# A change to a kernel

A Trainium2 kernel in raw Bass. Each change is traced through the code before it is run; then its result is given, and at the end why.

## The inputs

The reference program's inputs, by name, type and shape:

~~~text
x: float32 [6250, 128]
src: int32 [100000]
dst: int32 [100000]
edge_attr_16: float32 [100000, 16]
L0_gnn_Wk: float32 [128, 128]
L0_gnn_bk: float32 [128]
L0_gnn_Wq: float32 [128, 128]
L0_gnn_bq: float32 [128]
L0_gnn_Wv: float32 [128, 128]
L0_gnn_bv: float32 [128]
L0_gnn_Wa: float32 [128, 128]
L0_gnn_ba: float32 [128]
L0_gnn_rel_att: float32 [8, 16, 16]
L0_gnn_rel_msg: float32 [8, 16, 16]
L0_gnn_rel_pri: float32 [8]
L0_gnn_skip: float32 [1]
L1_gnn_We: float32 [16, 128]
L1_gnn_be: float32 [128]
L1_gnn_W1: float32 [4, 128, 128]
L1_gnn_b1: float32 [4, 128]
L1_gnn_W2: float32 [4, 128, 128]
L1_gnn_b2: float32 [4, 128]
L1_gnn_gamma: float32 [4, 128]
L1_gnn_beta: float32 [4, 128]
L2_gnn_W1: float32 [128, 128]
L2_gnn_b1: float32 [128]
L2_gnn_W2: float32 [128, 128]
L2_gnn_b2: float32 [128]
L3_gnn_W: float32 [128, 128]
L3_gnn_W_self: float32 [128, 128]
~~~

## The kernel

This version passes the check below. Parts that the changes do not touch are left out, as marked.

~~~python
from contextlib import ExitStack
import itertools
import numpy as np
import concourse.bass as bass
from concourse import mybir
def build_program(nc, t, out):
    f32, i32 = mybir.dt.float32, mybir.dt.int32
    ALU, ACT, AX = mybir.AluOpType, mybir.ActivationFunctionType, mybir.AxisListType
    ds = bass.ds
    P = 128
    N, D = t["x"].shape
    E, ED = t["edge_attr_16"].shape
    LAYERS = t["L1_gnn_W1"].shape[0]
    HEADS, DK = t["L0_gnn_rel_att"].shape[:2]
    J = 4
    CHUNK = J * P
    CHUNKS = -(-E // CHUNK)
    EP = CHUNKS * CHUNK
    WINDOWS = -(-N // P)
    NP = WINDOWS * P
    PAD_DST = NP - 1
    assert PAD_DST >= N
    STEPS = CHUNKS + WINDOWS - 1
    LAST = STEPS
    assert STEPS % 2 == 0 and CHUNKS % 4 == 0 and WINDOWS % 2 == 1
    RING = 7
    GROUP = 7
    assert CHUNKS % RING == 0 and WINDOWS % GROUP == 0
    FLAT = EP // P
    FH = J * HEADS
    AGGW = D + HEADS + 1
    COLS = D + HEADS + 1
    EPS = 1e-5
    FLOOR = -1.5e38
    CHUNK_, SLOT_, WIN_, GROUP_, END_ = (0, 255), (8, 7), (11, 63), (17, 7), (20, 1)
    UNROLL = 4
    BEFORE = 1
    ROWS = 2 * UNROLL
    assert LAST % UNROLL == 0 and GROUP >= UNROLL
    assert CHUNKS <= 255 and RING <= 7 and WINDOWS < 63 and WINDOWS // GROUP < 8
    assert LAST + ROWS <= 2 * P
    HALVES = ((0, 4), (4, 7))
    assert HALVES[-1][1] == GROUP
    N_ONEHOT = LAST + 2
    N_STEP = LAST + 1
    N_AGG = LAST
    ctx = ExitStack()
    with ctx:
        def sb(name, shape, dt=f32):
            return ctx.enter_context(nc.sbuf_tensor(name, shape, dt))
        def pb(name, shape, dt=f32):
            return ctx.enter_context(nc.psum_tensor(name, shape, dt))
        def sem(name):
            return ctx.enter_context(nc.semaphore(name))
        def dram(name, shape, dt=f32):
            return nc.dram_tensor(name, shape, dt).ap()
# ... lines 57 to 81 left out
        gates = q_res[:, :, :].rearrange("p w d -> p (w d)")[:, 0:RING * J * D]\
            .rearrange("p (s j d) -> p s j d", s=RING, j=J)
        assert D == P
        onehots = sb("onehots", [P, 4, J, P])
        onehot, msg = onehots[:, 0:2], onehots[:, 2:4]
# ... lines 87 to 89 left out
        GROUP_WORDS = GROUP * D
# ... lines 91 to 123 left out
        edge_nb = sb("edge_nb", [P, 2])
        iota_f = sb("iota_f", [P, P])
        ident = sb("ident", [P, P])
        node_id = sb("node_id", [P, WINDOWS + 1])
# ... lines 128 to 150 left out
        group_stats = sb("group_stats", [P, GROUP, 6])
        group_mv = sb("group_mv", [P, GROUP, 2])
        group_root = sb("group_root", [P, 3, GROUP])
        zero_col = sb("zero_col", [P, 1])
        root_all = sb("root_all", [P, 2, WINDOWS])
        rden = sb("rden", [P, GROUP, HEADS])
        kv_out = gate[:, :, 0:2, :].rearrange("p u j d -> p u (j d)")
        w_in = onehot[:, 0, 0:2, :]
        w_in_t = onehot[:, 0, 2:4, :]
        b_col = sb("b_col", [P, 2])
        b_mat = onehot[:, 1, 0:2, :]
        rel = onehot[:, 1, 2:4, :]
        pri = sb("pri", [P, HEADS])
        w_out = sb("w_out", [P, D])
        b_out = sb("b_out", [P, D])
        alpha = sb("alpha", [P, 2])
        w_edge = sb("w_edge", [P, J, D])
        w1 = sb("w1", [P, D])
        w2 = sb("w2", [P, D])
        b1_col = sb("b1_col", [P, 1])
        b2_row = sb("b2_row", [P, 3, D])
        w_conv = sb("w_conv", [P, 4, D])
        b_conv = sb("b_conv", [P, 2, D])
        zeros = sb("zeros", [P, (EP - E) * ED // P])
        ends = sb("ends", [P, 2, HEADS])
        chain_in = sb("chain_in", [HEADS, 2, P])
        chain_g = sb("chain_g", [HEADS, P])
        chain_c = sb("chain_c", [HEADS, P])
        carry = sb("carry", [P, HEADS])
        ps_seg = [pb("ps_seg0", [P, 512]), pb("ps_seg1", [P, 512])]
        ps_big = [pb("ps_big0", [P, 512]), pb("ps_big1", [P, 512])]
        ps_t = [pb("ps_t0", [P, 512]), pb("ps_t1", [P, 512])]
        ps_mm = [pb("ps_mm0", [P, 512]), pb("ps_mm1", [P, 512])]
        dst_loaded = sem("dst_loaded")
        consts_made = sem("consts_made")
        padded = sem("padded")
        padded_stored = sem("padded_stored")
        dst_ch_loaded = sem("dst_ch_loaded")
        lasts_loaded = sem("lasts_loaded")
        lasts_made = sem("lasts_made")
        lasts_spread = sem("lasts_spread")
        table_made = sem("table_made")
        table_stored = sem("table_stored")
        steps_loaded = sem("steps_loaded")
        cleared = sem("cleared")
        params_loaded = sem("params_loaded")
        x_loaded = sem("x_loaded")
        w_turned = sem("w_turned")
        w_copied = sem("w_copied")
        w_fused = sem("w_fused")
        w_ready = sem("w_ready")
        alpha_made = sem("alpha_made")
        vec = sem("vec")
        stats_made = sem("stats_made")
        att_chain = sem("att_chain")
        group_chain = [sem(f"group_chain{i}") for i in range(5)]
        residual_chain = sem("residual_chain")
        ln_ready = sem("ln_ready")
        h0_ready = sem("h0_ready")
        h0_turned = sem("h0_turned")
        h0t_ready = sem("h0t_ready")
        qkv_ready = sem("qkv_ready")
        qkv_kept = sem("qkv_kept")
        h0_kept = sem("h0_kept")
        table_cleared = sem("table_cleared")
        attr_padded = sem("attr_padded")
        kv_stored = [sem("kv_stored0"), sem("kv_stored1")]
# ... lines 218 to 239 left out
        onehot_ready = sem("onehot_ready")
# ... lines 241 to 255 left out
        node_turned = sem("node_turned")
# ... lines 257 to 280 left out
        CONV_PASS = L1_PASS + LAYERS
        LIN_PASS = CONV_PASS + 2
        sum_no = lambda k: k - 1
        onehot_no = lambda k, s: k * N_ONEHOT + s + (1 if isinstance(k, int) and k <= 1 else 2)
        GROUPS = WINDOWS // GROUP
        def wait_alone(eng, name, semaphore, value):
            eng.wait_ge(semaphore, value).then_inc(waits_alone[name], 1)
        def one_before(value, count):
            return nc.s_assert_within(value - 1, 0, count - 2, skip_runtime_bounds_check_because="it is inside an If of value != 0")
        class Chain:
            def __init__(self, eng, semaphore, base=0):
                self.eng, self.sem, self.base, self.n = eng, semaphore, base, 0
            def __call__(self, ins, alone=False):
                ins.then_inc(self.sem, 1)
                self.n += 1
                if alone:
                    wait_alone(self.eng, "dve", self.sem, self.base + self.n)
                else:
                    self.eng.wait_ge(self.sem, self.base + self.n)
        load_no = itertools.count()
        class StepRow:
            def __init__(self, rows, at):
                self.rows, self.at = rows, at
            def get(self, field, most, step=0):
                shift, mask = field
                value = (self.rows[self.at + step] >> shift) & mask
                return nc.s_assert_within(value, 0, most, skip_runtime_bounds_check_because="the table holds no more")
            def ends(self, step):
                return (self.rows[self.at + step] >> END_[0]) != 0
        def each_step(eng, name, body, after=None, buffers=2, behind=None):
            def load_rows(first):
                regs = [eng.alloc_register(f"{name}_row{i}_{next(load_no)}") for i in range(ROWS)]
                eng.load(regs, steps[0:1, ds(first, ROWS)])
                return [eng.snap(r, donate=True) for r in regs], regs
            rows_, regs = load_rows(0)
            body(0, 0, 0, StepRow(rows_, BEFORE))
            for r in regs:
                eng.free_register(r)
            with engine_loop(eng, 0, LAST // UNROLL) as i:
# ... lines 320 to 328 left out
                for r in regs:
                    eng.free_register(r)
        def engine_loop(eng, first, end):
            return eng.Fori(first, end)
        def each_window(eng, body):
            body(0, 0, 0)
            body(1, 1, 0)
            with engine_loop(eng, 1, WINDOWS // 2) as i:
                body(i * 2, 0, i)
                body(i * 2 + 1, 1, i)
            body(WINDOWS - 1, 0, WINDOWS // 2)
        def each_chunk(eng, slots, body):
            for r in range(slots):
                body(r, r, 0)
            with engine_loop(eng, 1, CHUNKS // slots - 1) as g:
                for r in range(slots):
                    body(g * slots + r, r, g)
            for r in range(slots):
                body(CHUNKS - slots + r, r, CHUNKS // slots - 1)
        def is_first(s):
            return isinstance(s, int) and s == 0
        def if_unsorted(eng, name):
            eng.wait_ge(order_known, 1)
            flag = eng.alloc_register(f"{name}_unsorted")
            eng.load([flag], unsorted[0:1, 0:1])
            return eng.If(eng.snap(flag, min_val=0, max_val=EP) != 0)
        ATTR_SPLIT = next(q for q in range(128, 0, -1) if E % q == 0 and q % 16 == 0) if E % 16 == 0 else 1
        full = (E // FLAT)
        rest = E - full * FLAT
        def loads_once():
            row = lambda a: a.partition_broadcast(P)
            col = lambda a: a.rearrange("(n a) -> n a", a=1)
            L = [
# ... lines 362 to 375 left out
            for j in range(J):
                L.append((w_edge[ED * j:ED * j + ED, j, :], t["L1_gnn_We"]))
                L.append((w_edge[J * ED:J * ED + 1, j, :],
                          t["L1_gnn_be"].rearrange("(a n) -> a n", a=1)))
            return L
        ctx.enter_context(nc.allow_non_contiguous_dma(reason="columns of at most 196 elements, a few times"))
        block = ctx.enter_context(nc.Block())
        @block.sync
        def _(sp):
# ... lines 385 to 434 left out
            def store_kv(w, u, turn):
                wait_alone(sp, "sp", qkv_kept, w + 1)
                sp.dma_start(kv_d[ds(w * P, P), :], kv_out[:, u, :]).then_inc(kv_stored[u], 16)
# ... lines 438 to 443 left out
            def chunk_pass(k, kind, read_sem, read_base, table=0, also=None):
# ... lines 445 to 449 left out
                def load_idx(c, r):
                    sp.dma_start(idx[:, r, :], idx_by_chunk[ds(table, 1), ds(c, 1)].rearrange("t c p j -> p (t c j)"))\
                        .then_inc(idx_loaded[r], 16)
                def give(c, r):
                    if gathers:
                        sp.sem_inc(slot_free, 1)
                    if kind == "scores":
                        sp.dma_start(dst_rows[:, r, :], dst_by_chunk[ds(c, 1), 0, :].broadcast_to([P, CHUNK]))\
                            .then_inc(dst_row_landed[r], 16)
                    if kind == "edges":
                        sp.dma_start(gates[:, r, :, :], gate_d[ds(c, 1)].rearrange("c p (j d) -> p (c j) d", d=D))\
                            .then_inc(gates_landed[r], 16)
                    if kind == "values":
                        sp.dma_start(vals[:, r, :, 0:D], v_d[ds(c, 1)].rearrange("c p (j d) -> p (c j) d", d=D))\
                            .then_inc(values_landed[r], 16)
# ... lines 465 to 478 left out
                def body(c, r, turn):
                    left = CHUNKS - c if isinstance(c, int) and c >= CHUNKS - slots else CHUNKS
                    if gathers and left > slots - 1:
                        load_idx(c + slots - 1, (r + slots - 1) % slots)
                    if left > ahead:
                        if not (isinstance(c, int) and c < 2):
                            until = sp.value_load(free_at[0:1, ds(c - 2, 1)], min_val=0, max_val=LAST + 1)
# ... lines 486 to 488 left out
                        give(c + ahead, (r + ahead) % slots)
                    if kind == "scores" and left > 1:
                        sp.wait_ge(dst_row_landed[(r + 1) % slots], (turn + (2 if r == slots - 1 else 1)) * 16)
                        sp.sem_inc(dst_row_ready, 1)
# ... lines 493 to 519 left out
            def layer_loads(l):
                one = lambda a: a[ds(l, 1)]
                sp.dma_start(w1[:, :], one(t["L1_gnn_W1"]).rearrange("l a b -> (l a) b")).then_inc(layer_weights, 16)
                sp.dma_start(w2[:, :], one(t["L1_gnn_W2"]).rearrange("l a b -> (l a) b")).then_inc(layer_weights, 16)
                sp.dma_start(b1_col[:, :], one(t["L1_gnn_b1"]).rearrange("l a -> a l")).then_inc(layer_weights, 16)
                for n, name in enumerate(("L1_gnn_b2", "L1_gnn_gamma", "L1_gnn_beta")):
                    sp.dma_start(b2_row[:, n, :], one(t[name]).broadcast_to([P, D])).then_inc(layer_weights, 16)
# ... lines 527 to 535 left out
        def _(pool):
# ... lines 537 to 540 left out
            nc.gpsimd.memset(edge_nb[:, :], -1.0)
            nc.gpsimd.iota(iota_f[:, :], [[1, P]], base=0, channel_multiplier=0,
                           allow_small_or_imprecise_dtypes=True)
            nc.gpsimd.iota(node_id[:, :], [[P, WINDOWS + 1]], base=0, channel_multiplier=1,
# ... lines 545 to 577 left out
            def gather_pass(k, table):
                first = isinstance(k, int) and k == 0
                target = kv_rows if first else ring
                before = 0 if first else (k - 1) * (CHUNKS // RING)
                def body(c, r, turn):
                    pool.wait_ge(idx_loaded[r], (before + turn + 1) * 16)
                    wait_alone(pool, "pool", slot_free, before * RING + c + 1)
                    for j in range(J):
                        pool.indirect_dma_start(
                            target[:, r, j, :], None, table,
                            bass.IndirectOffsetOnAxis(ap=idx[:, r, j:j + 1], axis=0)).then_inc(rows_landed[r], 16)
                each_chunk(pool, RING, body)
            def keep_h(w, u, turn):
                pool.wait_ge(h0_ready, w + 1)
                nc.gpsimd.tensor_copy(h_res[:, ds(w, 1), :], node_u[:, u:u + 1, :]).then_inc(h0_kept, 1)
# ... lines 593 to 596 left out
            def weigh(c, r, turn):
                wait_alone(pool, "pool", values_landed[r], (turn + 1) * 16)
                nc.gpsimd.tensor_copy(vals[:, r, :, D:D + HEADS],
                                      score[:, ds(c, 1), :].rearrange("p c (j h) -> p (c j) h", h=HEADS))
                nc.gpsimd.tensor_tensor(
                    out=vals[:, r, :, 0:D].rearrange("p j (h d) -> p j h d", d=DK),
                    in0=vals[:, r, :, 0:D].rearrange("p j (h d) -> p j h d", d=DK),
                    in1=score[:, ds(c, 1), :].rearrange("p c (j h a) -> p (c j) h a", h=HEADS, a=1)
                        .to_broadcast([P, J, HEADS, DK]),
                    op=ALU.mult).then_inc(weighted, 1)
            each_chunk(pool, RING, weigh)
# ... lines 608 to 611 left out
            for n in range(3):
                gather_pass(CONV_PASS + n, tables)
        @block.tensor
        def _(pe):
            pe.sem_inc(node_turned, 1)
            pe.wait_ge(consts_made, 3)
            pe.wait_ge(order_counted, 1)
            nc.tensor.matmul(ps_mm[1][:, 0:1], ones_row[:, :], sort_small[:, 0:1], start=True, stop=True)\
                .then_inc(order_summed, 1)
            with if_unsorted(pe, "pe"):
                pe.wait_ge(sort_tri_made, 1)
                with pe.Fori(0, NP) as i:
                    wait_alone(pe, "pe", sort_counted, i + 1)
                    nc.tensor.matmul(ps_mm[1][:, 0:1], sort_tri, sort_run[:, FLAT - 1:FLAT], start=True, stop=True)
                    nc.tensor.matmul(ps_mm[1][:, 1:2], ones_row[:, :], sort_run[:, FLAT - 1:FLAT], start=True, stop=True)\
                        .then_inc(sort_summed, 1)
            pe.wait_ge(lasts_made, 1)
            nc.tensor.matmul(ps_mm[0][:, 0:CHUNKS], ones_row[0:1, :], last_step[0:1, :],
                             start=True, stop=True).then_inc(lasts_spread, 1)
            pe.wait_ge(params_loaded, 16 * len(loads_once()))
            nc.tensor.transpose(ps_t[0][:, 0:P], w_in[:, 0, :], ident[:, :])
            nc.tensor.transpose(ps_t[0][:, P:2 * P], w_in[:, 1, :], ident[:, :]).then_inc(w_turned, 1)
            pe.wait_ge(w_copied, 1)
            for n in range(2):
                nc.tensor.matmul(ps_big[0][:, n * D:n * D + D], w_in_t[:, n, :], rel[:, n, :], start=True, stop=True)
                last = nc.tensor.matmul(ps_big[1][:, n * D:n * D + D], b_mat[:, n, :], rel[:, n, :], start=True, stop=True)
            last.then_inc(w_fused, 1)
            pe.wait_ge(w_ready, 1)
            def project(w, u):
                pe.wait_ge(h0t_ready, w + 1)
                if not (isinstance(w, int) and w < 2):
                    pe.wait_ge(qkv_kept, w - 1)
                nc.tensor.matmul(ps_big[u][:, 0:3 * D], node_t[:, u, :], w_qkv[:, :, :].rearrange("p a d -> p (a d)"),
                                 start=True, stop=True).then_inc(qkv_ready, 1)
            def turn_h0(w, u, turn):
                pe.wait_ge(h0_ready, w + 1)
                if not (isinstance(w, int) and w < 2):
                    pe.wait_ge(h0t_ready, w - 1)
                nc.tensor.transpose(ps_t[u][:, 0:P], node_u[:, u, :], ident[:, :]).then_inc(h0_turned, 1)
                if not is_first(w):
                    project(w - 1, 1 - u)
# ... lines 653 to 655 left out
            def spread_q(s, u, turn, row):
# ... lines 657 to 661 left out
                for j in range(J):
                    last = nc.tensor.matmul(ps_big[u][:, j * D:j * D + D], onehot_t[:, u, j, :],
                                            q_res[:, ds(row.get(WIN_, WINDOWS), 1), :].rearrange("p w d -> p (w d)"),
                                            start=True, stop=True)
                last.then_inc(q_spread, 1)
                if not is_first(s):
                    wait_alone(pe, "pe", ea_copied, s)
                    pe.wait_ge(gate_ready, s - 1)
                    nc.tensor.matmul(ps_mm[1 - u][:, :], attr_t[0:J * ED + 1, 1 - u, :],
                                     w_edge[0:J * ED + 1, :, :].rearrange("p j d -> p (j d)"),
                                     start=True, stop=True).then_inc(edge_projected, 1)
                wait_alone(pe, "pe", ea_loaded[u], (turn + 1) * 16)
                nc.tensor.transpose(ps_t[u][0:J * ED, 0:P], ea_in[:, u, :], ident[:, :]).then_inc(ea_turned, 1)
            each_step(pe, "pe", spread_q)
            pe.wait_ge(gate_ready, LAST + 1)
            for n in range(2):
                pe.wait_ge(ends_ready, n + 1)
                nc.tensor.transpose(ps_mm[0][0:HEADS, 0:P], ends[:, 0, :], ident[:, :])
                nc.tensor.transpose(ps_mm[0][0:HEADS, P:2 * P], ends[:, 1, :], ident[:, :]).then_inc(ends_turned, 1)
                pe.wait_ge(carry_row, n + 1)
                nc.tensor.transpose(ps_mm[1][:, 0:HEADS], chain_c[:, :], ident[0:HEADS, 0:HEADS]).then_inc(ends_turned, 1)
            def sum_segments(k, s, u, row, width, rhs, ready, ready_at):
                n = sum_no(k)
                pe.wait_ge(onehot_ready, onehot_no(k, s))
                for sem_, at in zip(ready, ready_at):
                    pe.wait_ge(sem_, at)
                if not is_first(s):
                    pe.wait_ge(agg_added, n * N_AGG + s - 1)
                else:
                    pe.wait_ge(agg_added, n * N_AGG)
                for j in range(J):
                    last = nc.tensor.matmul(ps_seg[u % 2][:, 0:width], onehots[:, u, j, :], rhs(j), start=j == 0, stop=j == J - 1)
                last.then_inc(segsum_ready, 1)
            def turn_group(n, g, halves):
                wait_alone(pe, "pe", node_in_ready, n * GROUPS + g + 1)
                wait_alone(pe, "pe", node_t_ready, (n * GROUPS + g) * 2 + (g * (len(halves) - 2) + 1))
                for (a, b), source, bank in halves:
                    for i in range(a, b):
                        last = nc.tensor.transpose(bank[:, (i - a) * P:(i - a + 1) * P], source[:, i, :], ident[:, :])
                    last.then_inc(node_turned, 1)
            def sum_products(n, g, halves, products, ready):
                wait_alone(pe, "pe", node_finished, n * GROUPS + g + 1)
                for h, (a, b) in enumerate(HALVES):
                    ready(h)
                    for i in range(a, b):
                        pairs = products(i)
                        for m, (left, right) in enumerate(pairs):
                            last = nc.tensor.matmul(ps_mm[h][:, (i - a) * D:(i - a + 1) * D], left, right,
                                                    start=m == 0, stop=m == len(pairs) - 1)
                    last.then_inc(node_mm2_ready, 1)
            of_window = lambda t_, i: t_[:, i * P:(i + 1) * P]
            halves_u = [(h, group_u, ps_t[n]) for n, h in enumerate(HALVES)]
            halves_self = [(h, self_u, ps_big[n]) for n, h in enumerate(HALVES)]
            def attend_turn(g):
                turn_group(0, g, halves_u)
            def attend_sum(g):
                sum_products(0, g, halves_u, lambda i: [(of_window(group_t, i), w_out[:, :])],
                             lambda h: wait_alone(pe, "pe", node_t_ready, g * 2 + (h + 2)))
            def attend(s, u, turn, row):
                slot = row.get(SLOT_, RING - 1)
                sum_segments(1, s, u, row, COLS, lambda j: vals[:, ds(slot, 1), j, :].rearrange("p s k -> p (s k)"),
                             (weighted,), (row.get(CHUNK_, CHUNKS - 1) + 1,))
            pe.wait_ge(ones_set, 1)
            each_step(pe, "pe", attend, buffers=4, behind={1: attend_turn, 2: attend_sum})
            attend_turn(GROUPS - 1)
            attend_sum(GROUPS - 1)
            with pe.Fori(0, LAYERS) as l:
                k = l + L1_PASS
                n = l + 1
                def layer_turn(g):
                    turn_group(n, g, halves_u)
                def layer_hidden(g):
                    wait_alone(pe, "pe", layer_weights, (l + 1) * 96)
                    for h, (a, b) in enumerate(HALVES):
                        wait_alone(pe, "pe", node_t_ready, (n * GROUPS + g) * 2 + (h + 2))
                        nc.tensor.matmul(ps_t[h][:, 0:(b - a) * P], w1[:, :], group_t[:, a * P:b * P],
                                         start=True, stop=True).then_inc(node_mm1_ready, 1)
                def layer_sum(g):
                    sum_products(n, g, halves_u, lambda i: [(of_window(group_h, i), w2[:, :])],
                                 lambda h: wait_alone(pe, "pe", node_h_ready, (l * GROUPS + g) * 2 + (h + 1)))
                def add_gates(s, c, slot, u):
                    wait_alone(pe, "pe", rows_ready, c + k * CHUNKS + 1)
                    wait_alone(pe, "pe", msg_ready, s + l * N_STEP - (0 if is_first(s) else 1))
                    for n, source in enumerate((gates, ring)):
                        last = nc.tensor.matmul(ps_big[u][:, :], ident[:, :],
                                                source[:, ds(slot, 1), :, :].rearrange("p s j d -> p (s j d)"),
                                                start=n == 0, stop=n == 1)
                    last.then_inc(gates_added, 1)
                add_gates(0, 0, 0, 0)
                def edge_layer(s, u, turn, row):
                    add_gates(s + 1, row.get(CHUNK_, CHUNKS - 1, 1), row.get(SLOT_, RING - 1, 1), 1 - u)
                    sum_segments(k, s, u, row, D, lambda j: msg[:, u, j, 0:D], (msg_ready,), (l * N_STEP + s + 1,))
# ... lines 754 to 759 left out
                def conv_turn(g):
                    turn_group(n_conv, g, halves_u if i_conv < 2 else halves_u + halves_self)
                def conv_sum(g):
                    if i_conv < 2:
                        sum_products(n_conv, g, halves_u, lambda i: [(of_window(group_t, i), w_conv[:, i_conv, :])],
                                     lambda h: wait_alone(pe, "pe", node_t_ready, g * 2 + (n_conv * GROUPS * 2 + h + 2)))
                    else:
                        sum_products(n_conv, g, halves_u, lambda i: [(of_window(group_t, i), w_conv[:, 2, :]),
                                                                    (of_window(self_t, i), w_conv[:, 3, :])],
                                     lambda h: wait_alone(pe, "pe", node_t_ready, g * 4 + (n_conv * GROUPS * 2 + h + 4)))
                def convolve(s, u, turn, row):
                    slot = row.get(SLOT_, RING - 1)
                    sum_segments(k, s, u, row, D, lambda j: ring[:, ds(slot, 1), j, :].rearrange("p s d -> p (s d)"),
                                 (rows_ready,), (row.get(CHUNK_, CHUNKS - 1) + (k * CHUNKS + 1),))
# ... lines 774 to 777 left out
        def _(act):
# ... lines 779 to 782 left out
            def norm_relu(w, u, turn):
                if not (isinstance(w, int) and w < 2):
                    act.wait_ge(h0_turned, w - 1)
                    act.wait_ge(h0_kept, w - 1)
                nc.scalar.activation(node_u[:, u, :], x_res[:, ds(w, 1), :].rearrange("p w d -> p (w d)"), ACT.Relu,
                                     bias=nmr[:, ds(w, 1)], scale=rstd[:, ds(w, 1)]).then_inc(h0_ready, 1)
# ... lines 789 to 793 left out
            def load_attr(chunk, u):
                act.dma_start(ea_in[:, u, :], attr_by_chunk[ds(chunk, 1)].rearrange("c p k -> p (c k)"))\
                    .then_inc(ea_loaded[u], 16)
            def make_gates(s, u, turn, row):
# ... lines 798 to 800 left out
                if not is_first(s):
                    wait_alone(act, "act", edge_projected, s)
                    nc.scalar.activation(gate[:, 1 - u, :, :].rearrange("p j d -> p (j d)"), ps_mm[1 - u][:, :], ACT.Silu)\
                        .then_inc(gate_ready, 1)
                act.wait_ge(ea_turned, s + 1)
                nc.scalar.copy(attr_t[0:J * ED, u, :], ps_t[u][0:J * ED, 0:P]).then_inc(ea_copied, 1)
                load_attr(row.get(CHUNK_, CHUNKS - 1, 2), u)
                if not is_first(s):
# ... lines 809 to 819 left out
            def store_group(n, g, table):
                wait_alone(act, "act", group_done, n * GROUPS + g + 1)
                act.dma_start(tab_d[ds(table, 1), ds(g * (GROUP * P), GROUP * P), :].rearrange("t (w p) d -> p (t w) d", p=P),
                              h_res[:, ds(g * GROUP, GROUP), :]).then_inc(group_stored, 16)
                nc.scalar.copy(agg[:, ds(g * GROUP, GROUP), 0:D], zero_col[:, :].rearrange("p (a b) -> p a b", a=1)
                               .to_broadcast([P, GROUP, D])).then_inc(agg_cleared, 1)
            def store_out(g):
                act.wait_ge(group_done, sum_no(LIN_PASS) * GROUPS + g + 1)
                if isinstance(g, int) and g == GROUPS - 1:
                    w0, whole = g * GROUP, N // P
                    act.dma_start(out[w0 * P:whole * P, :].rearrange("(w p) d -> p w d", p=P),
                                  x_res[:, w0:whole, :]).then_inc(out_stored, 16)
                    act.dma_start(out[whole * P:N, :], x_res[0:N - whole * P, whole, :]).then_inc(out_stored, 16)
                else:
                    act.dma_start(out[ds(g * (GROUP * P), GROUP * P), :].rearrange("(w p) d -> p w d", p=P),
                                  x_res[:, ds(g * GROUP, GROUP), :]).then_inc(out_stored, 16)
            copies_u = [(group_t, ps_t[n], h) for n, h in enumerate(HALVES)]
            copies_self = [(self_t, ps_big[n], h) for n, h in enumerate(HALVES)]
            def copy_group(n, g, copies):
                for m, (to, bank, (a, b)) in enumerate(copies):
                    act.wait_ge(node_turned, (n * GROUPS + g) * 2 + (g * (len(copies) - 2) + (m + 2)))
                    nc.scalar.copy(to[:, a * P:b * P], bank[:, 0:(b - a) * P]).then_inc(node_t_ready, 1)
# ... lines 842 to 846 left out
            with act.Fori(0, LAYERS) as l:
                def hidden(g):
                    for h, (a, b) in enumerate(HALVES):
                        act.wait_ge(node_mm1_ready, (l * GROUPS + g) * 2 + (h + 1))
                        nc.scalar.activation(group_h[:, a * P:b * P], ps_t[h][:, 0:(b - a) * P], ACT.Silu,
                                             bias=b1_col[:, 0:1]).then_inc(node_h_ready, 1)
                def layer_store(g):
                    hidden(g)
                    with act.If(g != 0):
                        store_group(l + 1, one_before(g, GROUPS), (l + 1) & 1)
                def relu(s, u, turn, row):
                    wait_alone(act, "act", segsum_ready, s + (l + 1) * N_STEP - (0 if is_first(s) else 1))
                    act.wait_ge(gates_added, l * N_ONEHOT + s + 1)
                    nc.scalar.activation(msg[:, u, :, 0:D], ps_big[u][:, :].rearrange("p (j d) -> p j d", d=D), ACT.Relu)\
                        .then_inc(msg_ready, 1)
                each_step(act, "act", relu, behind={2: lambda g: copy_group(l + 1, g, copies_u), 3: layer_store})
                copy_group(l + 1, GROUPS - 1, copies_u)
                hidden(GROUPS - 1)
                store_group(l + 1, GROUPS - 2, (l + 1) & 1)
                store_group(l + 1, GROUPS - 1, (l + 1) & 1)
            for i in range(3):
                k = CONV_PASS + i
                if i < 2:
                    store = lambda g: store_group(sum_no(k), g, (LAYERS + i + 1) % 2)
                else:
                    store = store_out
                copies = copies_u if i < 2 else copies_u + copies_self
                with engine_loop(act, 0, GROUPS - 1) as g:
                    copy_group(sum_no(k), g, copies)
                    store(g)
                copy_group(sum_no(k), GROUPS - 1, copies)
                store(GROUPS - 1)
        @block.vector
        def _(dve):
            V = nc.vector
            dve.sem_inc(node_finished, 1)
            chain = Chain(dve, vec)
            dve.wait_ge(consts_made, 3)
            OPS_ROOT = 13
            def inverse_root(do, y, x, add, v, t):
                do(V.tensor_scalar(v, x, add, None, ALU.add))
                do(V.tensor_single_scalar(t.bitcast(i32), v.bitcast(i32), 1, ALU.arith_shift_right))
                do(V.tensor_scalar(y.bitcast(i32), t.bitcast(i32), -1.0, float(0x5F3759DF), ALU.mult, ALU.add))
                do(V.tensor_scalar(v, v, -0.5, None, ALU.mult))
                for _ in range(3):
                    do(V.tensor_tensor(t, y, y, ALU.mult))
                    do(V.tensor_tensor(t, t, v, ALU.mult))
                    do(V.scalar_tensor_tensor(y, t, 1.5, y, ALU.add, ALU.mult))
            dve.wait_ge(dst_loaded, 64)
            V.tensor_copy(dst_flat[:, :], int_flat[:, :]).then_inc(padded, 1)
            V.tensor_scalar(src_flat[:, 1, :], src_flat[:, 0, :], float(NP), None, ALU.add).then_inc(padded, 1)
            dve.wait_ge(padded, 2)
            dve.wait_ge(nb_loaded, 32)
            chain(V.tensor_tensor(sort_run[:, 1:FLAT], dst_flat[:, 0:FLAT - 1], dst_flat[:, 1:FLAT], ALU.is_gt))
            chain(V.tensor_tensor(sort_run[:, 0:1], edge_nb[:, 0:1], dst_flat[:, 0:1], ALU.is_gt))
            chain(V.tensor_reduce(sort_small[:, 0:1], sort_run, AX.X, ALU.add))
            dve.sem_inc(order_counted, 1)
            dve.wait_ge(order_summed, 1)
            V.tensor_copy(unsorted[:, :], ps_mm[1][0:1, 0:1]).then_inc(order_known, 1)
            with if_unsorted(dve, "dve"):
                node, below, ahead = sort_small[:, 1:2], sort_small[:, 2:3], sort_small[:, 3:4]
                own = Chain(dve, sort_chain)
                own(V.tensor_scalar(sort_tri, iota_f[:, :], node_id[:, 0:1], None, ALU.is_gt))
                own(V.memset(sort_small[:, :], 0.0))
                own(V.memset(sort_pos, -1.0))
                dve.sem_inc(sort_tri_made, 1)
                OPS_NODE, OPS_MOVE, began = 7, 4, own.n
                with dve.Fori(0, NP) as i:
                    own = Chain(dve, sort_chain, i * OPS_NODE + began)
                    own(V.tensor_scalar(sort_mine, dst_flat[:, :], node, None, ALU.is_equal), alone=True)
                    own(V.tensor_tensor_scan(sort_run, sort_mine, zero_col[:, :].to_broadcast([P, FLAT]), 0.0,
                                             ALU.add, ALU.add), alone=True)
                    dve.sem_inc(sort_counted, 1)
                    wait_alone(dve, "dve", sort_summed, i + 1)
                    own(V.tensor_tensor(ahead, below, ps_mm[1][:, 0:1], ALU.add), alone=True)
                    own(V.tensor_tensor(below, below, ps_mm[1][:, 1:2], ALU.add), alone=True)
                    own(V.scalar_tensor_tensor(sort_run, sort_run, ahead, sort_mine, ALU.add, ALU.mult), alone=True)
                    own(V.tensor_tensor(sort_pos, sort_pos, sort_run, ALU.add), alone=True)
                    own(V.tensor_scalar(node, node, 1.0, None, ALU.add), alone=True)
                    assert own.n == OPS_NODE
                with dve.Fori(0, FLAT) as i:
                    wait_alone(dve, "dve", batches_moved, i + 1)
# ... lines 929 to 932 left out
                    own(V.tensor_scalar(sort_idx[:, 1:2], sort_pos[:, ds(i, 1)], float(EP), None, ALU.add), alone=True)
                    assert own.n == OPS_MOVE
                    dve.sem_inc(sort_ready, 1)
            dve.wait_ge(lasts_loaded, 16)
# ... lines 937 to 944 left out
            for v in range(3):
                for g in range(2):
                    chain(V.tensor_scalar(cmp[:, :], ps_mm[0][:, 0:CHUNKS], sid[:, v, g:g + 1], 0.0,
                                          ALU.is_lt, ALU.add, accum_out=cnt[:, v, g:g + 1]))
            chain(V.tensor_scalar(cf[:, :, :], cnt[:, :, :], float(CHUNKS - 1), None, ALU.min))
            chain(V.tensor_tensor(wf[:, :, :], sid[:, :, :], cf[:, :, :], ALU.subtract))
            chain(V.tensor_scalar(wf[:, :, :], wf[:, :, :], float(WINDOWS), 0.0, ALU.min, ALU.max))
            def divide(x, by, quotient, remainder):
                assert all((n * (65536 // by + 1)) >> 16 == n // by for n in range(256))
                whole_i, whole = div_i[0:x.shape[0], 0:x.shape[1]], div[0:x.shape[0], 0:x.shape[1]]
                chain(V.tensor_scalar(whole_i, x, float(65536 // by + 1), None, ALU.mult))
                chain(V.tensor_single_scalar(whole_i, whole_i, 16, ALU.arith_shift_right))
                chain(V.tensor_copy(whole, whole_i))
                if quotient is not None:
                    chain(V.tensor_copy(quotient, whole))
                chain(V.scalar_tensor_tensor(remainder, whole, -float(by), x, ALU.mult, ALU.add))
# ... lines 961 to 972 left out
            by_head = lambda a: a.rearrange("p (h d) -> p h d", d=DK)
            spread = lambda a: a.rearrange("p (h a) -> p h a", a=1).to_broadcast([P, HEADS, DK])
            chain(V.tensor_tensor(by_head(w_qkv[:, 0, :]), by_head(w_qkv[:, 0, :]), spread(pri[:, :]), ALU.mult))
            chain(V.tensor_tensor(by_head(b_qkv[:, 0, :]), by_head(b_qkv[:, 0, :]), spread(pri[:, :]), ALU.mult))
            for n in range(2):
                chain(V.tensor_copy(b_mat[:, n, :], b_col[:, n:n + 1].to_broadcast([P, P])))
            dve.wait_ge(w_turned, 1)
            V.tensor_copy(w_in_t[:, :, :].rearrange("p a d -> p (a d)"), ps_t[0][:, 0:2 * P]).then_inc(w_copied, 1)
            dve.wait_ge(w_fused, 1)
            chain(V.tensor_copy(w_qkv[:, 1:3, :].rearrange("p a d -> p (a d)"), ps_big[0][:, 0:2 * D]))
# ... lines 983 to 997 left out
            def keep_qkv(w, u, turn):
                dve.wait_ge(qkv_ready, w + 1)
                if not (isinstance(turn, int) and turn == 0):
                    dve.wait_ge(kv_stored[u], turn * 16)
                V.tensor_tensor(q_res[:, ds(w, 1), :], ps_big[u][:, 0:D].rearrange("p (w d) -> p w d", w=1),
                                b_qkv[:, 0:1, :], ALU.add)
                V.tensor_tensor(kv_out[:, u, :], ps_big[u][:, D:3 * D],
                                b_qkv[:, 1:3, :].rearrange("p a d -> p (a d)"), ALU.add).then_inc(qkv_kept, 1)
            def copy_h0t(w, u, turn):
                dve.wait_ge(h0_turned, w + 1)
                if not (isinstance(w, int) and w < 2):
                    dve.wait_ge(qkv_ready, w - 1)
                V.tensor_copy(node_t[:, u, :], ps_t[u][:, 0:P]).then_inc(h0t_ready, 1)
                if not is_first(w):
                    keep_qkv(w - 1, 1 - u, turn + u - 1)
# ... lines 1013 to 1017 left out
            def mark_nodes(s, u, c, slot, w):
                dve.wait_ge(dst_row_ready, c + 1)
                V.tensor_scalar(onehot_t[:, u, :, :].rearrange("p j e -> p e j"),
                                dst_rows[:, ds(slot, 1), :].rearrange("p s (e j) -> p (s e) j", j=J),
                                node_id[:, ds(w, 1)], None, ALU.is_equal).then_inc(onehot_ready, 1)
# ... lines 1023 to 1055 left out
            a_e, b_e = by_edge(scan_a), by_edge(scan_b)
            def scan(dst, goes_on, src, first, back):
                r = slice(None, None, -1) if back else slice(None)
                for h in range(HEADS):
                    start = FLOOR if first is None else first[:, h:h + 1]
                    last = V.tensor_tensor_scan(dst[:, r, h], goes_on[:, r], src[:, r, h], start, ALU.add, ALU.max)
                return last
            for n, (dst_, goes_on, src_, back) in enumerate(((a_e, same_prev, score_e, False), (b_e, same_next, a_e, True))):
                chain(scan(dst_, goes_on, src_, None, back))
                end = 0 if back else FLAT - 1
                chain(V.tensor_copy(ends[:, 0, :], dst_[:, end, :]))
                chain(V.tensor_reduce(ends[:, 1, 0:1], goes_on[:, :], AX.X, ALU.min))
                V.tensor_copy(ends[:, 1, 1:HEADS], ends[:, 1, 0:1].to_broadcast([P, HEADS - 1])).then_inc(ends_ready, 1)
                dve.wait_ge(ends_turned, 2 * n + 1)
                chain(V.tensor_copy(chain_in[:, :, :].rearrange("h a p -> h (a p)"), ps_mm[0][0:HEADS, 0:2 * P]))
                r = slice(None, None, -1) if back else slice(None)
                chain(V.tensor_tensor_scan(chain_g[:, r], chain_in[:, 1, r], chain_in[:, 0, r], FLOOR, ALU.add, ALU.max))
                chain(V.memset(chain_c[:, :], FLOOR))
                if back:
                    V.tensor_copy(chain_c[:, 0:P - 1], chain_g[:, 1:P]).then_inc(carry_row, 1)
                else:
                    V.tensor_copy(chain_c[:, 1:P], chain_g[:, 0:P - 1]).then_inc(carry_row, 1)
                dve.wait_ge(ends_turned, 2 * n + 2)
                chain(V.tensor_copy(carry[:, :], ps_mm[1][:, 0:HEADS]))
                chain(scan(dst_, goes_on, src_, carry, back))
            V.tensor_tensor(a_e, score_e, b_e, ALU.subtract).then_inc(shifted, 1)
            dve.wait_ge(shifted, 1)
            chain(V.memset(agg[:, :, :], 0.0))
            dve.wait_ge(h0_kept, WINDOWS)
            dve.wait_ge(gate_stored, LAST * 16)
            for g in range(GROUPS):
                seven = slice(g * GROUP, (g + 1) * GROUP)
                chain(V.scalar_tensor_tensor(group_y[:, :, :], h_res[:, seven, :], alpha[:, 1:2],
                                             b_out[:, :].rearrange("p (a d) -> p a d", a=1).to_broadcast([P, GROUP, D]),
                                             ALU.mult, ALU.add))
                chain(V.tensor_tensor(x_res[:, seven, :], x_res[:, seven, :], group_y[:, :, :], ALU.add))
            def mark_edges(k, s, u, c, w):
                V.scalar_tensor_tensor(onehots[:, u, :, :],
                                       iota_f[:, :].rearrange("p (a n) -> p a n", a=1).to_broadcast([P, J, P]),
                                       win_base[:, ds(w, 1)],
                                       dst_of(c).rearrange("p (j a) -> p j a", a=1).to_broadcast([P, J, P]),
                                       ALU.add, ALU.is_equal).then_inc(onehot_ready, 1)
            def begin_pass(k):
                dve.wait_ge(segsum_ready, sum_no(k) * N_STEP)
                if not (isinstance(k, int) and k == 1):
                    wait_alone(dve, "dve", agg_cleared, sum_no(k) * GROUPS)
                mark_edges(k, 0, 0, 0, 0)
            def mark_next(k, s, u, row):
                dve.wait_ge(segsum_ready, sum_no(k) * N_STEP + s)
                mark_edges(k, s + 1, 1 - u, row.get(CHUNK_, CHUNKS - 1, 1), row.get(WIN_, WINDOWS, 1))
            def add_previous(k, s, u, row, width):
                dve.wait_ge(agg_added, s - 1 + sum_no(k) * N_AGG)
                mine = win(agg, row.get(WIN_, WINDOWS - 1, -1), width)
                V.tensor_tensor(mine, mine, ps_seg[(u + 1) % 2][:, 0:width], ALU.add).then_inc(agg_added, 1)
            def update_groups(k, start, finish, halves=2):
                n = sum_no(k)
                def end_group(g):
                    wait_alone(dve, "dve", node_mm2_ready, (n * GROUPS + g) * 2 + 2)
                    finish(g)
                def after(s, row):
                    with dve.If(row.ends(-1 - UNROLL)):
                        end_group(row.get(GROUP_, GROUPS - 1, -1 - UNROLL))
                    with dve.If(row.ends(-1)):
                        g = row.get(GROUP_, GROUPS - 1, -1)
                        wait_alone(dve, "dve", node_turned, (n * GROUPS + g) * 2 + (g * (halves - 2) + 1))
                        wait_alone(dve, "dve", agg_added, s + n * N_AGG)
                        start(g)
                return after, lambda: end_group(GROUPS - 1)
            def of_half(a, g, h):
                first, end = HALVES[h]
                return a[:, ds(g * GROUP + first, end - first), :]
            def summed(h):
                first, end = HALVES[h]
                return ps_mm[h][:, 0:(end - first) * D].rearrange("p (w d) -> p w d", d=D)
            def win(a, w, width=D):
                return a[:, ds(w, 1), 0:width].rearrange("p w d -> p (w d)")
            def grp(a, g, width=D):
                return a[:, ds(g * GROUP, GROUP), 0:width]
            across = lambda a: a.rearrange("p (w a) -> p w a", a=1).to_broadcast([P, GROUP, D])
            down = lambda a: a.rearrange("p (a d) -> p a d", a=1).to_broadcast([P, GROUP, D])
            mean_of = lambda i: group_mv[:, i, 0:1]
            over_deviation = lambda i: group_root[:, 2, i:i + 1]
            def take_statistics(do, y, g):
                for i in range(GROUP):
                    last = V.bn_stats(group_stats[:, i, :], win(y, g * GROUP + i))
                do(last, alone=True)
                for i in range(GROUP):
                    last = V.bn_aggr(group_mv[:, i, :], group_stats[:, i, :])
                do(last)
                inverse_root(do, group_root[:, 2, :], group_mv[:, :, 1], EPS, group_root[:, 0, :], group_root[:, 1, :])
            def normalise(do, y, g):
                take_statistics(do, y, g)
                for i in range(GROUP):
                    last = V.tensor_scalar(group_y[:, i, :], win(y, g * GROUP + i), mean_of(i), over_deviation(i),
                                           ALU.subtract, ALU.mult)
                do(last)
            OPS_STATISTICS = 2 + OPS_ROOT
            OPS_NORM = OPS_STATISTICS + 1
            OPS_ATT = 1 + OPS_NORM
            def start_attention(g):
                do = Chain(dve, att_chain, g * 2)
                do(V.tensor_scalar(rden[:, :, :], agg[:, ds(g * GROUP, GROUP), D:D + HEADS], 1e-30, None, ALU.max), alone=True)
                do(V.reciprocal(rden[:, :, :], rden[:, :, :]), alone=True)
                V.tensor_tensor(group_u.rearrange("p w (h d) -> p w h d", d=DK),
                                grp(agg, g).rearrange("p w (h d) -> p w h d", d=DK),
                                rden[:, :, :].rearrange("p w (h a) -> p w h a", a=1).to_broadcast([P, GROUP, HEADS, DK]),
                                ALU.mult).then_inc(node_in_ready, 1)
            def finish_attention(g):
                do = Chain(dve, group_chain[0], g * OPS_ATT)
                for h in range(2):
                    last = V.scalar_tensor_tensor(of_half(x_res, g, h), summed(h), alpha[:, 0:1], of_half(x_res, g, h),
                                                  ALU.mult, ALU.add)
                do(last, alone=True)
                dve.sem_inc(node_finished, 1)
                normalise(do, x_res, g)
                V.tensor_scalar(grp(h_res, g), group_y[:, :, :], 0.0, None, ALU.max).then_inc(group_done, 1)
                assert do.n == OPS_ATT
            begin_pass(1)
            def mark_ahead(s, u, row, n):
                mark_edges(1, s + n, (u + n) % 4, row.get(CHUNK_, CHUNKS - 1, n), row.get(WIN_, WINDOWS, n))
            def attend(s, u, turn, row):
                if is_first(s):
                    mark_ahead(s, u, row, 1)
                mark_ahead(s, u, row, 2)
                if not is_first(s):
                    dve.wait_ge(segsum_ready, s)
                    add_previous(1, s, u, row, AGGW)
# ... lines 1183 to 1186 left out
            OPS_LAYER, OPS_RESIDUAL = OPS_STATISTICS + 4, 1 + OPS_NORM + 1
            with dve.Fori(0, LAYERS) as l:
                k = l + L1_PASS
                def start_layer(g):
                    V.tensor_tensor(group_u, grp(h_res, g), grp(agg, g), ALU.add).then_inc(node_in_ready, 1)
                def finish_layer(g):
                    do = Chain(dve, group_chain[1], (l * GROUPS + g) * OPS_LAYER)
                    wait_alone(dve, "dve", layer_weights, (l + 1) * 96)
                    for h in range(2):
                        last = V.tensor_tensor(of_half(h_res, g, h), of_half(h_res, g, h), summed(h), ALU.add)
                    do(last, alone=True)
                    dve.sem_inc(node_finished, 1)
                    do(V.tensor_tensor(grp(h_res, g), grp(h_res, g), down(b2_row[:, 0, :]), ALU.add), alone=True)
                    take_statistics(do, h_res, g)
                    for i in range(GROUP):
                        last = V.scalar_tensor_tensor(group_y[:, i, :], win(h_res, g * GROUP + i), mean_of(i),
                                                      b2_row[:, 1, :], ALU.subtract, ALU.mult)
                    do(last)
                    for i in range(GROUP):
                        last = V.scalar_tensor_tensor(win(h_res, g * GROUP + i), group_y[:, i, :], over_deviation(i),
                                                      b2_row[:, 2, :], ALU.mult, ALU.add)
                    do(last, alone=True)
                    assert do.n == OPS_LAYER
                    with dve.If(l == LAYERS - 1):
                        own = Chain(dve, residual_chain, g * OPS_RESIDUAL)
                        own(V.tensor_tensor(grp(x_res, g), grp(x_res, g), grp(h_res, g), ALU.add), alone=True)
                        normalise(own, x_res, g)
                        own(V.scalar_tensor_tensor(grp(h_res, g), group_y[:, :, :], 0.0, across(dinv[:, ds(g * GROUP, GROUP)]),
                                                   ALU.max, ALU.mult), alone=True)
                        assert own.n == OPS_RESIDUAL
                    dve.sem_inc(group_done, 1)
                begin_pass(k)
                def edge_layer(s, u, turn, row):
                    mark_next(k, s, u, row)
                    if not is_first(s):
                        add_previous(k, s, u, row, D)
# ... lines 1223 to 1225 left out
            OPS_CONV = (2, 3 + OPS_NORM, 0)
            for i in range(3):
                k = CONV_PASS + i
                def start_conv(g):
                    if i < 2:
                        V.tensor_tensor(group_u, grp(h_res, g), grp(agg, g), ALU.add).then_inc(node_in_ready, 1)
                    else:
                        V.tensor_copy(group_u, grp(agg, g))
                        V.tensor_copy(self_u, grp(h_res, g)).then_inc(node_in_ready, 1)
                def finish_conv(g):
# ... lines 1236 to 1241 left out
                    else:
                        for h, (first, end) in enumerate(HALVES):
                            over = dinv[:, ds(g * GROUP + first, end - first)].rearrange("p (w a) -> p w a", a=1)\
                                .to_broadcast([P, end - first, D])
                            last = V.tensor_tensor(of_half(h_res, g, h), summed(h), over, ALU.mult)
                        do(last, alone=True)
                        dve.sem_inc(node_finished, 1)
                        do(V.tensor_tensor(grp(h_res, g), grp(h_res, g), down(b_conv[:, i, :]), ALU.add), alone=True)
# ... lines 1250 to 1252 left out
                        else:
# ... lines 1254 to 1256 left out
                            V.tensor_scalar(grp(h_res, g), group_y[:, :, :], 0.0, None, ALU.max).then_inc(group_done, 1)
                    assert do.n == OPS_CONV[i]
                begin_pass(k)
                def convolve(s, u, turn, row):
                    mark_next(k, s, u, row)
                    if not is_first(s):
                        add_previous(k, s, u, row, D)
# ... lines 1264 to 1266 left out
_INS = ['x', 'src', 'dst', 'edge_attr_16', 'L0_gnn_Wk', 'L0_gnn_bk', 'L0_gnn_Wq', 'L0_gnn_bq', 'L0_gnn_Wv', 'L0_gnn_bv',
# ... lines 1268 to 1270 left out
def kernel(**inputs):
# ... lines 1272 to 1277 left out
    for name in _INS:
        a = _np.ascontiguousarray(inputs[name])
        arrays[f"in_{name}"] = a
        aps[name] = nc.dram_tensor(f"in_{name}", a.shape, _mybir.dt.from_np(a.dtype), kind="ExternalInput").ap()
    out = nc.dram_tensor("out_x", inputs["x"].shape, _mybir.dt.float32, kind="ExternalOutput").ap()
    build_program(nc, aps, out)
    return _run(nc, [arrays], core_ids=[0]).results[0]["out_x"]
~~~

## The check

Each version is built for the chip and then run in the instruction-level simulator with its race detector on. The run must end, and the outputs must be finite and agree with the reference within bounds. A version can fail by a data race, a semaphore race, a deadlock, NaN or inf, wrong values, a read of memory that it has not written, or a refusal by the build. The simulator fills memory that was never written with NaN and refuses most reads of bytes that still belong to an earlier tile.

## Change 1, to the kernel above

~~~diff
--- before.py
+++ after.py
@@ -181,6 +181,8 @@
         ps_big = [pb("ps_big0", [P, 512]), pb("ps_big1", [P, 512])]
         ps_t = [pb("ps_t0", [P, 512]), pb("ps_t1", [P, 512])]
         ps_mm = [pb("ps_mm0", [P, 512]), pb("ps_mm1", [P, 512])]
+        numbers = ps_t[1][:, 3 * P:4 * P]
+        assert HALVES[1][1] - HALVES[1][0] <= 3
         dst_loaded = sem("dst_loaded")
         consts_made = sem("consts_made")
         padded = sem("padded")
@@ -892,6 +894,7 @@
                     do(V.tensor_tensor(t, y, y, ALU.mult))
                     do(V.tensor_tensor(t, t, v, ALU.mult))
                     do(V.scalar_tensor_tensor(y, t, 1.5, y, ALU.add, ALU.mult))
+            chain(V.tensor_copy(numbers, iota_f[:, :]))
             dve.wait_ge(dst_loaded, 64)
             V.tensor_copy(dst_flat[:, :], int_flat[:, :]).then_inc(padded, 1)
             V.tensor_scalar(src_flat[:, 1, :], src_flat[:, 0, :], float(NP), None, ALU.add).then_inc(padded, 1)
@@ -1091,7 +1094,7 @@
                 chain(V.tensor_tensor(x_res[:, seven, :], x_res[:, seven, :], group_y[:, :, :], ALU.add))
             def mark_edges(k, s, u, c, w):
                 V.scalar_tensor_tensor(onehots[:, u, :, :],
-                                       iota_f[:, :].rearrange("p (a n) -> p a n", a=1).to_broadcast([P, J, P]),
+                                       numbers.rearrange("p (a n) -> p a n", a=1).to_broadcast([P, J, P]),
                                        win_base[:, ds(w, 1)],
                                        dst_of(c).rearrange("p (j a) -> p j a", a=1).to_broadcast([P, J, P]),
                                        ALU.add, ALU.is_equal).then_inc(onehot_ready, 1)
~~~

### Trace

1. The hunks:
 - Hunk 1 names `numbers = ps_t[1][:, 3 * P:4 * P]`, fp32 columns 384..511 of the second `ps_t` tensor, and adds an assert on `HALVES`.
 - Hunk 2 adds `chain(V.tensor_copy(numbers, iota_f[:, :]))` on the vector queue, before `dve.wait_ge(dst_loaded, 64)`; semaphore `vec` rises by one more.
 - Hunk 3 makes `mark_edges` read `numbers` (PSUM) where it read `iota_f` (SBUF).

2. Hunk 1, space. `ps_t[1]` is `[P, 512]` fp32, 2048 bytes per partition, one whole bank. The slice is its last 512 bytes, and nothing is newly allocated. `HALVES = ((0, 4), (4, 7))`, so 7 - 4 = 3 and the assert holds.

3. Who overwrites columns 384..511? The printed writers of `ps_t[1]` are:
 - `turn_h0`: `ps_t[u][:, 0:P]`.
 - `spread_q`: `ps_t[u][0:J * ED, 0:P]`.
 - `turn_group` with half (4, 7): (i - 4) = 0, 1, 2, columns 0..383.
 - `layer_hidden`: `ps_t[h][:, 0:(b - a) * P]`, for h=1 columns 0..383.

 The four-window half goes to `ps_t[0]`, and `halves_self` goes to `ps_big`. A `start=True` clears written-bits over the bank but no data, as the Trainium skill's PSUM page says. The constant therefore survives every printed write, so no wrong value arises from overwriting.

4. Hunk 2, first write before first read. `dve.wait_ge(consts_made, 3)` stands earlier on the same queue. The builders' increments are left out, but the kernel already has a read of `iota_f` for sorting, inside `if_unsorted`, after that wait, so the wait likely covers the builder. `chain` increments `vec` and waits for `base + n`, so the copy completes before anything later on the vector queue. Later calls of the same object count from its own `n`. Whether an unprinted line names an absolute `vec` value is not visible. The first printed PE write to the bank is `turn_h0` at w=1, after `consts_made`, the sort exchange and the parameter work. PE cannot pass `order_counted`, which the vector engine increments after the copy. That closes the start.

5. Hunk 3, operand legality. `scalar_tensor_tensor` now has one tensor in PSUM (`numbers`), one in SBUF (`dst_of(c)`), a pointer scalar `win_base`, and an SBUF output. The skill's PSUM page allows VectorE at most one PSUM tensor input, and pointer scalars do not count. fp32 at byte 1536 is aligned. The broadcast is a zero step in a later dim, and partitions stay in dim 0. Values 0..127 are exact, so the comparison is unchanged.

6. Is each `mark_edges` ordered against other engines' access to this bank? In the attention pass, the vector engine runs `mark_ahead(s, u, row, 2)` before `dve.wait_ge(segsum_ready, s)`. On PE, `behind={1: attend_turn, ...}` runs `turn_group(0, g, halves_u)`, whose second half writes `ps_t[1]`. Its start condition is `node_in_ready`, raised by the vector engine's own `start_attention`. After that increment the vector queue continues with the next step's `mark_ahead`, reading bank `ps_t[1]`. No printed wait on `node_turned` stands before that read; the one in `after` precedes `start(g)` and asks for n=0: 2*g + 1 with halves 2 replaced by g*0, namely the previous group's count. PE transposes for group g and the vector read may therefore overlap.

7. The same in a layer, a middle trip. `mark_next` waits only for `segsum_ready` = n*N_STEP + s, raised by `sum_segments` at step s. A `turn_group` issued after that sum on PE has no increment the mark awaits. `layer_hidden` also writes `ps_t[1]`. ScalarE joins in: `copy_group` reads `bank[:, 0:(b - a) * P]` and `hidden` reads `ps_t[1]`, both gated by PE semaphores, never by the vector engine's marks. The first GNN pass already has a group finishing every seven windows, so this recurs.

8. Do disjoint columns save it? The columns differ: 0..383 against 384..511. All 128 partitions are touched by both sides, hence all four quadrants. The skill's PSUM page reports that two engines on one bank and quadrant collide even at disjoint columns, reads against reads included, and that the hardware does not stall. The original kept `ps_t` free of vector reads in these phases, with ScalarE and PE alternating through `node_turned` and `node_t_ready`. The new reader joins no such handshake, so this is an unordered bank conflict.

9. Semaphores and hangs. `onehot_ready` still gets one increment per mark, and no wait was removed. The only added wait is the chain's own, met by its own copy. No deadlock follows.

10. Weighing: data, legality and counts hold. The fault is the vector engine's read of `numbers` in bank `ps_t[1]` alongside PE transposes or ScalarE copies of that bank, met first in the attention pass when the first group is turned. The forecast is a race of the bank-conflict kind; the residual doubt is whether the detector judges by bank or by bytes.

Verdict before the run: it fails with a data race (chance of passing: 21 in 100).

### Result

The version failed with a data race.

~~~text
PsumBankConflict: PSUM bank conflict (core 0): DVE READ(ps_t1) and the earlier PE WRITE(ps_t1) both use PSUM bank 5, partitions 0-31, and nothing orders them: the earlier instruction is PE instruction #1932 and engine DVE is only synchronized with PE instructions through #1917.
Prior Instruction I-4842 :  PE Matmult out=[dt.float32@ps_t1_set+256:[[512, 128], [1, 128]]] in=[dt.float32@ident_set:[[128, 128], [1, 128]], dt.float32@nodes_set+768:[[2688, 128], [1, 128]]] start_tensor_calc=True stop_tensor_calc=True is_transpose=True tile_size=(128, 128) tile_position=(0, 0)  update:S[node_turned]++1
Current Instruction I-7809 : DVE TensorScalarPtr out=[dt.float32@onehots_set+1536:[[2048, 128], [1, 512]]] in=[dt.float32@ps_t1_set+384:[[512, 128], [0, 4], [1, 128]], dt.float32@win_base_set:R[DVE_tmp_7816][[50, 128], [1, 1]], dt.float32@dst_ch_set:R[DVE_tmp_7824][[784, 128], [1, 4], [0, 128]]] op0=AluOpType.add reverse0=False op1=AluOpType.is_equal reverse1=False apply_transpose=False is_tensor_scalar_addr=False is_scalar_tensor_tensor=True is_tensor_tensor_scan=False negate_second_output=False  update:S[onehot_ready]++1
~~~

## Trying a fix

Steps 6 and 8 found this: the PE write at `ps_t1`+256 is `turn_group`'s window 6 transpose, the DVE read at +384 a mark. One repair is a bank that PE leaves alone during marks: `ps_seg`, chosen by step parity, because sums already wait for marks and adds.

~~~diff
--- before.py
+++ after.py
@@ -182,6 +182,6 @@
         ps_t = [pb("ps_t0", [P, 512]), pb("ps_t1", [P, 512])]
         ps_mm = [pb("ps_mm0", [P, 512]), pb("ps_mm1", [P, 512])]
-        numbers = ps_t[1][:, 3 * P:4 * P]
-        assert HALVES[1][1] - HALVES[1][0] <= 3
+        numbers = [bank[:, 3 * P:4 * P] for bank in ps_seg]
+        assert COLS <= 3 * P
         dst_loaded = sem("dst_loaded")
         consts_made = sem("consts_made")
@@ -895,5 +895,6 @@
                     do(V.tensor_tensor(t, t, v, ALU.mult))
                     do(V.scalar_tensor_tensor(y, t, 1.5, y, ALU.add, ALU.mult))
-            chain(V.tensor_copy(numbers, iota_f[:, :]))
+            V.tensor_copy(numbers[0], iota_f[:, :])
+            chain(V.tensor_copy(numbers[1], iota_f[:, :]))
             dve.wait_ge(dst_loaded, 64)
             V.tensor_copy(dst_flat[:, :], int_flat[:, :]).then_inc(padded, 1)
@@ -1093,7 +1094,7 @@
                                              ALU.mult, ALU.add))
                 chain(V.tensor_tensor(x_res[:, seven, :], x_res[:, seven, :], group_y[:, :, :], ALU.add))
-            def mark_edges(k, s, u, c, w):
+            def mark_edges(k, s, u, c, w, bank):
                 V.scalar_tensor_tensor(onehots[:, u, :, :],
-                                       numbers.rearrange("p (a n) -> p a n", a=1).to_broadcast([P, J, P]),
+                                       numbers[bank].rearrange("p (a n) -> p a n", a=1).to_broadcast([P, J, P]),
                                        win_base[:, ds(w, 1)],
                                        dst_of(c).rearrange("p (j a) -> p j a", a=1).to_broadcast([P, J, P]),
@@ -1103,8 +1104,8 @@
                 if not (isinstance(k, int) and k == 1):
                     wait_alone(dve, "dve", agg_cleared, sum_no(k) * GROUPS)
-                mark_edges(k, 0, 0, 0, 0)
+                mark_edges(k, 0, 0, 0, 0, 0)
             def mark_next(k, s, u, row):
                 dve.wait_ge(segsum_ready, sum_no(k) * N_STEP + s)
-                mark_edges(k, s + 1, 1 - u, row.get(CHUNK_, CHUNKS - 1, 1), row.get(WIN_, WINDOWS, 1))
+                mark_edges(k, s + 1, 1 - u, row.get(CHUNK_, CHUNKS - 1, 1), row.get(WIN_, WINDOWS, 1), 1 - u)
             def add_previous(k, s, u, row, width):
                 dve.wait_ge(agg_added, s - 1 + sum_no(k) * N_AGG)
@@ -1175,12 +1176,14 @@
                 assert do.n == OPS_ATT
             begin_pass(1)
-            def mark_ahead(s, u, row, n):
-                mark_edges(1, s + n, (u + n) % 4, row.get(CHUNK_, CHUNKS - 1, n), row.get(WIN_, WINDOWS, n))
+            def mark_ahead(s, u, row, n, bank):
+                mark_edges(1, s + n, (u + n) % 4, row.get(CHUNK_, CHUNKS - 1, n), row.get(WIN_, WINDOWS, n), bank)
             def attend(s, u, turn, row):
                 if is_first(s):
-                    mark_ahead(s, u, row, 1)
-                mark_ahead(s, u, row, 2)
-                if not is_first(s):
+                    mark_ahead(s, u, row, 1, 1)
+                    dve.wait_ge(segsum_ready, 1)
+                    mark_ahead(s, u, row, 2, 0)
+                else:
                     dve.wait_ge(segsum_ready, s)
+                    mark_ahead(s, u, row, 2, (u + 1) % 2)
                     add_previous(1, s, u, row, AGGW)
             after, end_last = update_groups(1, start_attention, finish_attention)
~~~

Each mark now reads the `ps_seg` bank whose last sum is finished and whose next sum waits for that mark or for the following `agg_added`. The sums write only the low columns, so the constant survives. Of the marks, the extra wait for sum 0 needs only mark 0, so no deadlock should follow, and counts stay the same. The remaining risks are a left-out user of `ps_seg` and the written-bits after `start=True`. Chance of passing: 84 in 100.

The patched version passed the check.

The run confirms that the checker finds every printed use of `ps_seg` ordered against the marks, and that the constant survives `start=True` there; the patched version was not run on a chip. The patch cures the fault and keeps the PSUM operand. Its choice of bank rests on `u` following the step's parity, which `each_step` sets in lines that are partly left out. It gives up one step of lookahead: in attention, mark s + 2 now follows sum s - 1, and at step 0 sum 0. The forecast names only the latter as a wait. Neither was tested alone.

## Why change 1 failed

Bank and quadrant decide, not bytes. The rule comes from the message and the Trainium skill's PSUM page. Before the change these lines were safe because the marks read `iota_f` in SBUF, so their order against PE's work on the `ps_t` banks did not matter.

By that page a chip would be harmed whenever the two overlap: `PSUM_COLLISION`, status 1004, wrong reads. No chip run is shown.

The trace in hindsight. Step 7 is off by one: the value `n*N_STEP + s` that `mark_next` awaits is reached by `sum_segments` at step s - 1, since each step from 0 on adds one; its conclusion that the mark awaits no later `turn_group` is unaffected. Step 6 decided the case; its count 2*g + 1 recounts correctly, since PE starts with `pe.sem_inc(node_turned, 1)` and each earlier group adds two. Step 8 supplied the rule that disjoint columns do not help. The result settles step 10's doubt: the checker judges by bank and partitions. Step 6's order of `after` and the next body rests on `each_step`, which is partly left out, and was not marked so. Step 7's layer conflict and its ScalarE reads were not reported, as the run stopped first; in the patched version no mark reads a `ps_t` bank, so neither remains.

To carry over. When a constant is moved into spare columns of a PSUM bank, check every other engine's access to that whole bank and quadrant during the constant's write and each later read of it; unused columns keep the stored constant from being overwritten, but they do not order the accesses.
